# A change to a kernel

A Trainium2 kernel in Tile for eight cores. Each change is traced through the code before it is run; then its result is given, and at the end why.

## The reference

~~~python
import numpy as np
import jax
import jax.numpy as jnp
def _softmax(x, axis=-1):
    return jax.nn.softmax(x, axis=axis)
def _gelu(x):
    return jax.nn.gelu(x, approximate=True)
def _silu(x):
    return jax.nn.silu(x)
def _sigmoid(x):
    return jax.nn.sigmoid(x)
def _layernorm(x, axis=-1, eps=1e-05):
    m = jnp.mean(x, axis=axis, keepdims=True)
    v = jnp.var(x, axis=axis, keepdims=True)
    return (x - m) / jnp.sqrt(v + eps)
def _scatter_add(tgt, idx, src, axis=0):
    return tgt.at[idx].add(src)
def _segment_sum(src, seg, n):
    return jax.ops.segment_sum(src, seg, n)
kernel_name = 'mk_prb_d1_jaxref_r8_b42707'
def setup_float32(seed: int=0):
    np.random.seed(seed)
    _w = jnp.asarray
    def _L0_attn_setup():
        import jax, jax.numpy as jnp
        import numpy as np
        B, T, D, R = (4, 256, 128, 32)
        key = jax.random.key(0)
        kx, ku = jax.random.split(key)
        x = jax.random.normal(kx, (B, T, D), dtype=jnp.float32)
        U = jax.random.normal(ku, (D, R), dtype=jnp.float32) * 0.05
        return {'x': x, 'U': U}
    _L0_attn_in = _L0_attn_setup()
    def _L0_ffn_setup():
        import jax, jax.numpy as jnp
        import numpy as np
        B, S, H = (4, 256, 128)
        E, K = (8, 2)
        I_R, I_S = (4 * H, 8 * H)
        CAP_FACTOR = 1.25
        SCALE = 1.0
        key = jax.random.key(0)
        ks = jax.random.split(key, 9)
        std = 0.02
        return {'x': jax.random.normal(ks[0], (B, S, H), jnp.float32), 'router_w': std * jax.random.normal(ks[1], (E, H), jnp.float32), 'rg': std * jax.random.normal(ks[2], (E, H, I_R), jnp.float32), 'ru': std * jax.random.normal(ks[3], (E, H, I_R), jnp.float32), 'rd': std * jax.random.normal(ks[4], (E, I_R, H), jnp.float32), 'sg': std * jax.random.normal(ks[5], (H, I_S), jnp.float32), 'su': std * jax.random.normal(ks[6], (H, I_S), jnp.float32), 'sd': std * jax.random.normal(ks[7], (I_S, H), jnp.float32)}
    _L0_ffn_in = _L0_ffn_setup()
    _d = {'L0_attn_x': _L0_attn_in['x'], 'L0_attn_U': _L0_attn_in['U'], 'L0_ffn_router_w': _L0_ffn_in['router_w'], 'L0_ffn_rg': _L0_ffn_in['rg'], 'L0_ffn_ru': _L0_ffn_in['ru'], 'L0_ffn_rd': _L0_ffn_in['rd'], 'L0_ffn_sg': _L0_ffn_in['sg'], 'L0_ffn_su': _L0_ffn_in['su'], 'L0_ffn_sd': _L0_ffn_in['sd']}
    _x0 = _d['L0_attn_x']
    _d['L0_attn_x'] = jax.random.normal(jax.random.fold_in(jax.random.key(0), 1), (4, 512, 128), dtype=_x0.dtype)
    del _x0
    return _d
def reference_float32(L0_attn_x, L0_attn_U, L0_ffn_router_w, L0_ffn_rg, L0_ffn_ru, L0_ffn_rd, L0_ffn_sg, L0_ffn_su, L0_ffn_sd):
    def _L0_attn_ref(x, U):
        import jax, jax.numpy as jnp
        import numpy as np
        B, T, D, R = (4, 256, 128, 32)
        y = jnp.einsum('btd,dr->btr', x, U)
        n = jnp.sum(y * y, axis=-1)
        cross = jnp.einsum('btr,bjr->btj', y, y)
        dist_sq = n[:, :, None] + n[:, None, :] - 2.0 * cross
        attn = jax.nn.softmax(-dist_sq, axis=-1)
        return jnp.einsum('btj,bjd->btd', attn, x)
    def _L0_ffn_ref(x, router_w, rg, ru, rd, sg, su, sd):
        import jax, jax.numpy as jnp
        import numpy as np
        B, S, H = (4, 256, 128)
        E, K = (8, 2)
        I_R, I_S = (4 * H, 8 * H)
        CAP_FACTOR = 1.25
        SCALE = 1.0
        b, s, h = x.shape
        T = b * s
        capacity = max(int(CAP_FACTOR * T / E), 1)
        xf = x.reshape(T, h)
        eps = jnp.finfo(x.dtype).eps
        xn = xf * jax.lax.rsqrt(jnp.mean(xf * xf, axis=-1, keepdims=True) + eps)
        logits = xn @ router_w.T
        probs = jax.nn.softmax(logits, axis=-1)
        topk_p, topk_i = jax.lax.top_k(probs, K)
        rw = topk_p / jnp.sum(topk_p, axis=-1, keepdims=True)
        one_hot = jax.nn.one_hot(topk_i, E, dtype=x.dtype)
        mask = one_hot.sum(1)
        wdense = (one_hot * rw[..., None]).sum(1)
        sel = mask.T.astype(bool)
        order = jnp.argsort(~sel, axis=1, stable=True)
        dispatch = order[:, :capacity]
        count = sel.sum(axis=1)
        valid = (jnp.arange(capacity)[None, :] < count[:, None]).astype(x.dtype)
        xg = xf[dispatch]
        gate = jax.nn.silu(jnp.einsum('ech,ehi->eci', xg, rg))
        up = jnp.einsum('ech,ehi->eci', xg, ru)
        eout = jnp.einsum('eci,eih->ech', gate * up, rd)
        w = jnp.take_along_axis(wdense.T, dispatch, axis=1)
        contrib = eout * (w * valid)[..., None]
        routed = jnp.zeros_like(xf).at[dispatch.reshape(-1)].add(contrib.reshape(-1, h))
        shared = jax.nn.silu(x @ sg) * (x @ su) @ sd
        return shared + SCALE * routed.reshape(b, s, h)
    x = L0_attn_x
    xn = _layernorm(x, axis=-1)
    x = x + _L0_attn_ref(xn, L0_attn_U) + _L0_ffn_ref(xn, L0_ffn_router_w, L0_ffn_rg, L0_ffn_ru, L0_ffn_rd, L0_ffn_sg, L0_ffn_su, L0_ffn_sd)
    return x
_drawn_inputs = setup_float32
def setup_float32(seed=0):
    import zlib
    import numpy as np
    out = dict(_drawn_inputs(seed))
    spreads = {}
    factors = {'L0_attn_U': 8.0,
     'L0_ffn_router_w': 8.0,
     'L0_ffn_rg': 8.0,
     'L0_ffn_ru': 8.0,
     'L0_ffn_rd': 8.0,
     'L0_ffn_sg': 6.802,
     'L0_ffn_su': 6.762,
     'L0_ffn_sd': 6.765}
    for name, (base, spread) in spreads.items():
        noise = np.random.default_rng([zlib.crc32(name.encode()), seed]).standard_normal(out[name].shape)
        drawn = base * np.exp(spread * noise) if base else spread * noise
        out[name] = jnp.asarray(drawn.astype(out[name].dtype))
    for name, factor in factors.items():
        out[name] = (out[name] * factor).astype(out[name].dtype)
    return out
def setup_inputs():
    return {k: jnp.asarray(v).astype(jnp.bfloat16) for k, v in setup_float32(0).items()}
def reference(**inputs):
    out = reference_float32(**{k: v.astype(jnp.float32) for k, v in inputs.items()})
    return jax.tree.map(lambda v: v.astype(jnp.bfloat16), out)
~~~

## The kernel

This version passes the check below.

~~~python
import concourse.bass as bass
from concourse import mybir
A = mybir.AluOpType
F = mybir.ActivationFunctionType
AX = mybir.AxisListType
BF = mybir.dt.bfloat16
FH = mybir.dt.float16
FP = mybir.dt.float32
ENG = mybir.EngineType
CAP = 320
CHUNKS = [(0, 128), (128, 128), (256, 64)]
BIG = 1024.0
OFFMAX = 400.0
LN_EPS = 1e-5
RMS_EPS = 1.1920928955078125e-07
NR = 132
def input_shard_spec():
    return {
        "L0_attn_x": (("core_a", "core_b"), "hbm", None),
        "L0_ffn_rg": (("core_a", "core_b", "hbm"), None, None),
        "L0_ffn_ru": (("core_a", "core_b", "hbm"), None, None),
        "L0_ffn_rd": (("core_a", "core_b", "hbm"), None, None),
    }
def kernel(tc, ins, outs):
    nc = tc.nc
    with (
        tc.sbuf_pool(name="sb", bufs=1) as sb,
        tc.psum_pool(name="ps", bufs=1) as ps,
        tc.manual_schedule(engines={ENG.PE, ENG.Activation, ENG.DVE, ENG.Pool, ENG.SP}),
    ):
        body(tc, nc, sb, ps, ins, outs)
def body(tc, nc, sb, ps, ins, outs):
    V, G, T, SC = nc.vector, nc.gpsimd, nc.tensor, nc.scalar
    x_d = ins["L0_attn_x"][:, :, :].rearrange("a t h -> (a t) h")
    out_d = outs[0][:, :, :].flatten_outer_dims().rearrange("(r i q j) h -> i q r (j h)", r=8, i=2, j=2)
    def S(shape, dtype, name):
        return sb.tile(shape, dtype, name=name)
    def P(shape, dtype, name, bank):
        return ps.tile(shape, dtype, name=name, tag=bank, bufs=1)
    x = S([128, 2, 128], BF, "x")
    nc.sync.dma_start(out=x[:], in_=x_d.rearrange("(i p) h -> p i h", i=2))
    SC.preload_act_table(F.Sqrt)
    rwt = S([128, 8], BF, "rwt")
    with nc.allow_non_contiguous_dma("2 KB"):
        SC.dma_start(out=rwt[:], in_=ins["L0_ffn_router_w"][:, :].rearrange("e h -> h e"))
    rg = S([128, 512], BF, "rg")
    nc.sync.dma_start(out=rg[:], in_=ins["L0_ffn_rg"][:, :, :].rearrange("e h i -> h (e i)"))
    ru = S([128, 512], BF, "ru")
    nc.sync.dma_start(out=ru[:], in_=ins["L0_ffn_ru"][:, :, :].rearrange("e h i -> h (e i)"))
    sg = S([128, 1024], BF, "sg")
    nc.sync.dma_start(out=sg[:], in_=ins["L0_ffn_sg"][:, :])
    su = S([128, 1024], BF, "su")
    nc.sync.dma_start(out=su[:], in_=ins["L0_ffn_su"][:, :])
    u = S([128, 32], BF, "u")
    nc.sync.dma_start(out=u[:], in_=ins["L0_attn_U"][:, :])
    rd = S([128, 4, 128], BF, "rd")
    sd = S([128, 8, 128], BF, "sd")
    ones_b = S([128, 128], BF, "ones_b")
    V.memset(ones_b[:], 1.0)
    wz = S([128, 512], BF, "wz")
    V.memset(wz[:], 0.0)
    xw_all = S([128, 8, 2 * NR], BF, "xw_all")
    V.memset(xw_all[:].rearrange("p r (i f) -> p r i f", i=2)[:, :, :, 1:2], 1.0)
    kq_all = S([128, 8, 256], BF, "kq_all")
    kq_all = S([32, 8, 256], BF, "kq_all")
    pid_v = V.partition_id()
    ident = S([128, 128], BF, "ident")
    G.affine_select(out=ident[:], in_=ones_b[:], pattern=[[-1, 128]], compare_op=A.is_equal,
                    fill=0.0, base=0, channel_multiplier=1)
    tri_i = S([128, 128], BF, "tri_i")
    G.affine_select(out=tri_i[:], in_=ones_b[:], pattern=[[1, 128]], compare_op=A.is_ge,
                    fill=0.0, base=0, channel_multiplier=-1)
    rot = S([128, 128], BF, "rot")
    G.affine_select(out=rot[:], in_=ones_b[:], pattern=[[-1, 128]], compare_op=A.is_equal,
                    fill=0.0, base=-1, channel_multiplier=1)
    G.affine_select(out=rot[:, 0:127], in_=rot[:, 0:127], pattern=[[0, 127]], compare_op=A.is_ge,
                    fill=-1.0, base=-1, channel_multiplier=1)
    pint = S([128, 1], mybir.dt.int32, "pint")
    G.iota(pint[:], [[0, 1]], base=0, channel_multiplier=1)
    tri_b = S([128, 128], BF, "tri_b")
    V.scalar_tensor_tensor(tri_b[:], ident[:], BIG - 1.0, tri_i[:], A.mult, A.add)
    V.tensor_scalar(pint[:], pint[:], 15, None, A.bitwise_and)
    eps2 = S([128, 2], FP, "eps2")
    V.memset(eps2[:, 0:1], LN_EPS)
    V.memset(eps2[:, 1:2], RMS_EPS * LN_EPS)
    before = S([128, 16, 16], BF, "before")
    V.memset(before[:, 8:16], 0.0)
    cap16 = S([128, 16], FP, "cap16")
    V.memset(cap16[:], float(CAP))
    offi = S([128, 17], mybir.dt.int32, "offi")
    V.memset(offi[:, 0:1], 0)
    ks = S([128, 512], BF, "ks")
    qt = S([128, 256], BF, "qt")
    SC.copy(qt[:], wz[:, 0:256])
    SC.copy(ks[:], wz[:])
    SC.activation(ks[32:64], wz[32:64], F.Copy, bias=-1.0)
    xgb = S([128, 256], BF, "xgb")
    V.memset(xgb[:, 192:256], 0.0)
    eh = [S([128, 4, 128], BF, f"eh{k}") for k in range(3)]
    V.memset(eh[2][:, :, 64:128], 0.0)
    pwarm = P([128, 512], FP, "pwarm", "b")
    def warm(n, cols=128):
        for _ in range(n):
            T.matmul(pwarm[:, 0:cols], lhsT=ones_b[:], rhs=wz[:, 0:cols], start=True, stop=True)
    msg = S([128, 32], BF, "msg")
    msg_all = S([128, 8, 32], BF, "msg_all")
    xw = S([128, 2 * NR], BF, "xw")
    xn = xw[:].rearrange("p (i f) -> p i f", i=2)
    xn_all = xw_all[:].rearrange("p r (i f) -> p r i f", i=2)
    cw = S([128, 16], BF, "cw")
    cw_all = S([128, 8, 16], BF, "cw_all")
    nk = S([128, 2], FP, "nk")
    nk_all = S([128, 8, 2], FP, "nk_all")
    eo = [S([n, 128], BF, f"eo{k}") for k, (_, n) in enumerate(CHUNKS)]
    eo_all = [S([128, n // 16, 128], BF, f"eo_all{k}") for k, (_, n) in enumerate(CHUNKS)]
    fin = S([128, 2, 128], BF, "fin")
    fin_d = S([128, 8, 2, 128], BF, "fin_d")
    pf = S([128, 1], FP, "pf")
    V.tensor_copy(pf[:], pint[:])
    pid_t = T.partition_id()
    warm(2, 384)
    warm(1, 256)
    shared = [msg_all[:], xw_all[:], cw_all[:], kq_all[:], nk_all[:]] + [t[:] for t in eo_all] + [fin_d[0:64], fin_d[64:128]]
    with tc.collective(replica_groups=[list(range(8))], shared_outs=shared, sems=11) as cc:
        s_msg, s_xa, s_xb, s_xc, s_kq, s_nk, s_e0, s_e1, s_e2, s_f0, s_f1 = cc.sems
        s_e = [s_e0, s_e1, s_e2]
        iota_c = S([128, 128, 4], BF, "iota_c")
        G.iota(iota_c[:], [[1, 128], [0, 4]], base=1, channel_multiplier=0,
               allow_small_or_imprecise_dtypes=True)
        cidx = S([128, 20], FP, "cidx")
        G.iota(cidx[:], [[16, 20]], base=int(BIG), channel_multiplier=0, allow_small_or_imprecise_dtypes=True)
        em = S([128, 2, 8], BF, "em")
        G.affine_select(out=em[:], in_=ones_b[:, 0:16].rearrange("p (i e) -> p i e", i=2), pattern=[[0, 2], [-16, 8]],
                        compare_op=A.is_ge, fill=0.0, base=0, channel_multiplier=1)
        G.affine_select(out=em[:], in_=em[:], pattern=[[0, 2], [16, 8]],
                        compare_op=A.is_ge, fill=0.0, base=15, channel_multiplier=-1)
        def bcast(dst, src, sem):
            n = cc.remote_dma_broadcast_einops(dst, src, remote_sem=sem, repeat="R p f -> S p R f")
            cc.wait_inc(sem, n, acquire=[dst])
        pxt = P([128, 2, 128], BF, "pxt", "g0")
        for i in range(2):
            T.transpose(pxt[:, i], x[:, i], ident[:])
        warm(2)
        pws = P([128, 8], FP, "pws", "g2")
        T.matmul(pws[:], lhsT=ones_b[:], rhs=rwt[:], start=True, stop=True)
        xt = S([128, 2, 128], BF, "xt")
        SC.copy(xt[:], pxt[:])
        warm(2)
        st = S([128, 2, 6], FP, "st")
        mv = S([128, 2, 2], FP, "mv")
        for i in range(2):
            V.bn_stats(st[:, i], x[:, i])
        for i in range(2):
            V.bn_aggr(mv[:, i], st[:, i])
        sq = S([128, 4], FP, "sq")
        SC.activation(sq[:, 0:2], mv[:, :, 1], F.Sqrt, bias=eps2[:, 0:1])
        SC.activation(sq[:, 2:4], mv[:, :, 1], F.Sqrt, scale=1.0 + RMS_EPS, bias=eps2[:, 1:2])
        SC.preload_act_table(F.Silu)
        rs = S([128, 4], FP, "rs")
        pl = P([128, 2, 8], FP, "pl", "a")
        for i in range(2):
            T.matmul(pl[:, i], lhsT=xt[:, i], rhs=rwt[:], start=True, stop=True)
        warm(1)
        prg = P([128, 512], FP, "prg", "s0")
        T.matmul(prg[:], lhsT=rot[:], rhs=rg[:], start=True, stop=True)
        pru = P([128, 512], FP, "pru", "s1")
        T.matmul(pru[:], lhsT=rot[:], rhs=ru[:], start=True, stop=True)
        corr = S([128, 2, 8], FP, "corr")
        V.tensor_tensor(corr[:], pws[:].unsqueeze(1).to_broadcast([128, 2, 8]),
                        mv[:, :, 0:1].to_broadcast([128, 2, 8]), A.mult)
        lg = S([128, 2, 8], FP, "lg")
        m8 = S([128, 2, 8], FP, "m8")
        def layernorm(i):
            V.tensor_scalar(xn[:, i, 2:130], x[:, i], mv[:, i, 0:1], rs[:, i:i + 1], A.subtract, A.mult)
        V.reciprocal(rs[:, 0:2], sq[:, 0:2])
        V.tensor_tensor(lg[:], pl[:], corr[:], A.subtract)
        layernorm(0)
        bcast(xw_all[:, :, 2:130], xw[:, 2:130], s_xa)
        for i in range(2):
            V.max(m8[:, i], lg[:, i])
        V.reciprocal(rs[:, 2:4], sq[:, 2:4])
        sel = S([128, 2, 8], BF, "sel")
        V.tensor_tensor(sel[:], lg[:], m8[:, :, 1:2].to_broadcast([128, 2, 8]), A.is_ge)
        pp = P([128, 2, 8], FP, "pp", "g3")
        T.matmul(pp[:], lhsT=tri_i[:], rhs=sel[:], start=True, stop=True)
        pc = P([128, 16], FP, "pc", "g2")
        T.matmul(pc[:], lhsT=ones_b[:], rhs=sel[:].rearrange("p i e -> p (i e)"), start=True, stop=True)
        sm = S([128, 2], FP, "sm")
        zb = S([128, 2], FP, "zb")
        V.tensor_tensor(sm[:], m8[:, :, 0], m8[:, :, 1], A.add)
        layernorm(1)
        V.scalar_tensor_tensor(zb[:], sm[:], -0.5, rs[:, 2:4], A.mult, A.mult)
        V.tensor_tensor(msg[:, 0:16].rearrange("p (i e) -> p i e", i=2), pp[:], sel[:], A.mult)
        V.tensor_copy(msg[:, 16:32], pc[:])
        bcast(msg_all[:], msg[:], s_msg)
        bcast(xw_all[:, :, NR + 2:NR + 130], xw[:, NR + 2:NR + 130], s_xb)
        pxn = P([128, 2, 128], BF, "pxn", "g1")
        for i in range(2):
            T.transpose(pxn[:, i], xn[:, i, 2:130], ident[:])
        xnt = S([128, 256], BF, "xnt")
        V.tensor_copy(xnt[:], pxn[:].rearrange("p i t -> p (i t)"))
        pk = P([128, 256], FP, "pk", "a")
        rep = S([128, 2, 8, 16], BF, "rep")
        V.tensor_copy(rep[:], sel[:].unsqueeze(3).to_broadcast([128, 2, 8, 16]))
        reps = [rep[:, i].rearrange("p e b -> p (e b)") for i in range(2)]
        th = S([128, 2, 8], FP, "th")
        for i in range(2):
            SC.activation(th[:, i], lg[:, i], F.Tanh, scale=rs[:, 2 + i:3 + i], bias=zb[:, i:i + 1])
        V.tensor_scalar(cw[:], th[:].rearrange("p i e -> p (i e)"), 0.5, 0.5, A.mult, A.add)
        V.memset(rd[:, 0, 0:1], 0.0)
        bcast(cw_all[:], cw[:], s_xc)
        G.tensor_scalar(cidx[:], cidx[:], pf[:], None, A.add)
        G.tensor_copy(before[:, 0:8], em[:].rearrange("p i e -> p (i e)").unsqueeze(1).to_broadcast([128, 8, 16]))
        pid_g = G.partition_id()
        nc.sync.dma_start(out=rd[:], in_=ins["L0_ffn_rd"][:, :, :].rearrange("e (p k) h -> p (e k) h", k=4))
        nc.sync.dma_start(out=sd[:], in_=ins["L0_ffn_sd"][:, :].rearrange("(p k) h -> p k h", k=8))
        hs = [S([128, 2, 256], BF, f"hs{c}") for c in range(4)]
        sgs = [S([128, 2, 256], BF, f"sgs{c}") for c in range(4)]
        pus, pgs = [None] * 4, [None] * 4
        def shared_g(c, bank, js=(0, 1)):
            if 0 in js:
                pgs[c] = P([128, 2, 256], FP, f"pg{c}", bank)
            for j in js:
                T.matmul(pgs[c][:, j], lhsT=sg[:, 2 * c + j::8], rhs=xnt[:], start=True, stop=True)
        def shared_u(c, bank, js=(0, 1)):
            if 0 in js:
                pus[c] = P([128, 2, 256], FP, f"pu{c}", bank)
            for j in js:
                T.matmul(pus[c][:, j], lhsT=su[:, 2 * c + j::8], rhs=xnt[:], start=True, stop=True)
        def shared_silu(c):
            SC.activation(sgs[c][:], pgs[c][:], F.Silu)
        def shared_up(c):
            sus = S([128, 2, 256], BF, f"sus{c}")
            SC.copy(sus[:], pus[c][:])
            pus[c] = sus
        def shared_mult(c, eng):
            eng.tensor_tensor(hs[c][:], sgs[c][:], pus[c][:], A.mult)
        pyb = P([128, 320], FP, "pyb", "b")
        py, pyt = pyb[0:32, 0:256], pyb[:, 256:320].rearrange("p (i d) -> p i d", i=2)
        T.matmul(py, lhsT=u[:], rhs=xnt[:], start=True, stop=True)
        for i in range(2):
            T.matmul(pyt[:, i], lhsT=xnt[:, i * 128:(i + 1) * 128], rhs=u[:], start=True, stop=True)
        T.matmul(pk[:, 0:128], lhsT=reps[0], rhs=tri_b[:], start=True, stop=True)
        T.matmul(pk[:, 128:256], lhsT=reps[0], rhs=ones_b[:], start=True, stop=False)
        T.matmul(pk[:, 128:256], lhsT=reps[1], rhs=tri_b[:], start=False, stop=True)
        shared_g(0, "g0")
        rgd = S([128, 512], BF, "rgd")
        SC.copy(rgd[:], prg[:])
        SC.copy(qt[0:32], py)
        yt = S([128, 2, 32], BF, "yt")
        SC.copy(yt[:], pyt)
        SC.activation(qt[32:64], py, F.Square, scale=0.5 ** 0.5)
        shared_silu(0)
        shared_u(0, "g1")
        shared_up(0)
        shared_g(1, "g2")
        shared_silu(1)
        shared_u(1, "g3")
        shared_up(1)
        qc = S([128, 2, 8, 2], BF, "qc")
        for j in (1, 0):
            V.tensor_copy(qc[:, j], msg_all[:].rearrange("p r (k i e) -> p k r i e", k=2, i=2)[:, j, :, :, bass.ds(pid_v, 1)]
                          .rearrange("p r i o -> p r (i o)"))
        V.tensor_tensor_scan(offi[:, 1:17], qc[:, 1].rearrange("p r i -> p (r i)"), cap16[:], 0.0, A.add, A.min)
        oh = S([128, 128, 16], BF, "oh")
        def dispatch_onehot(h):
            V.tensor_tensor(oh[:, :, 4 * h:4 * h + 4], iota_c[:],
                            qc[:, 0, 2 * h:2 * h + 2].rearrange("p r i -> p (r i)").unsqueeze(1).to_broadcast([128, 128, 4]),
                            A.is_equal)
        dispatch_onehot(0)
        V.tensor_copy(xn_all[:, :, :, 130], cw_all[:].rearrange("p r (i e) -> p r i e", i=2)
                      [:, :, :, bass.ds(pid_v, 1)].rearrange("p r i o -> p r (i o)"))
        dispatch_onehot(1)
        dispatch_onehot(2)
        posx = S([128, 4, 256], FH, "posx")
        V.tensor_copy(posx[:, 0], pk[:])
        dispatch_onehot(3)
        shared_u(2, "b", (0,))
        pxg = P([128, CAP + 128], FP, "pxg", "s0")
        T.matmul(pxg[:], lhsT=ones_b[:], rhs=wz[:, 0:CAP + 128], start=True, stop=False)
        _, first = nc.values_load_multi_w_load_instructions(
            offi[0:1, 0:16], engines=(ENG.PE,), min_val=0, max_val=CAP,
            skip_runtime_bounds_check_because="sums of counts, capped by the min above")
        bcast(kq_all[:], qt[0:32], s_kq)
        ysq = S([128, 2, 32], FP, "ysq")
        G.tensor_tensor(ysq[:], yt[:], yt[:], A.mult)
        kb_g = (pid_g // 2) * 2
        shared_mult(0, G)
        G.tensor_copy(ks[0:32], kq_all[:, bass.ds(kb_g, 2)].rearrange("p r t -> p (r t)"))
        shared_mult(1, G)
        rud = S([128, 512], BF, "rud")
        V.tensor_copy(rud[:], pru[:])
        thr = S([128, 20], FP, "thr")
        V.tensor_reduce(nk[:], ysq[:], AX.X, A.add, negate=True)
        cnt = S([128, 8, 16], FP, "cnt")
        off = S([128, 1], FP, "off")
        V.scalar_tensor_tensor(cnt[:], msg_all[:, :, 16:32], 1.0, before[:, bass.ds(8 - pid_v, 8)], A.mult, A.mult,
                               accum_out=off[:])
        V.tensor_scalar(off[:], off[:], OFFMAX, -1.0, A.min, A.mult)
        for g in range(1, 4):
            V.tensor_scalar(posx[:, g], posx[:, 0], -32.0 * g, None, A.add)
        V.tensor_scalar(thr[:], cidx[:], off[:], None, A.add)
        bcast(nk_all[:], nk[:], s_nk)
        for t in range(16):
            T.matmul(pxg[:, bass.ds(first[t], 128)], lhsT=xn_all[:, t // 2, t % 2, 3:131], rhs=oh[:, :, t],
                     start=False, stop=(t == 15))
            if t == 3:
                shared_u(2, "b", (1,))
            if t in (5, 7):
                shared_g(3, "g0", (t // 7,))
            if t in (9, 11):
                shared_g(2, "a", (t // 11,))
            if t == 13:
                shared_u(3, "g1", (0,))
        shared_u(3, "g1", (1,))
        shared_up(2)
        xga = S([128, 128], BF, "xga")
        xgt = [xga[:], xgb[:, 0:128], xgb[:, 128:192]]
        SC.copy(xga[:], pxg[:, 0:128])
        V.tensor_copy(xgb[:, 0:192], pxg[:, 128:320])
        shared_silu(2)
        shared_mult(2, G)
        nb = S([128, 4], FP, "nb")
        G.tensor_copy(nb[:].rearrange("p (r i) -> p r i", i=2), nk_all[:, bass.ds(kb_g, 2)])
        eg = [S([128, 4, n], BF, f"eg{k}") for k, (_, n) in enumerate(CHUNKS)]
        wv = S([128, 3], FP, "wv")
        pe, peg, peu = [None] * 3, [None] * 3, [None] * 3
        def gate_up(k, bg, bu):
            c0, n = CHUNKS[k]
            if bg == bu:
                both = P([128, 2, 4, n], FP, f"pegu{k}", bg)
                peg[k], peu[k] = both[:, 0], both[:, 1]
            else:
                peg[k] = P([128, 4, n], FP, f"peg{k}", bg)[:]
                peu[k] = P([128, 4, n], FP, f"peu{k}", bu)[:]
            for j in range(4):
                T.matmul(peg[k][:, j], lhsT=rgd[:, j::4], rhs=xgt[k], start=True, stop=True)
            for j in range(4):
                T.matmul(peu[k][:, j], lhsT=rud[:, j::4], rhs=xgt[k], start=True, stop=True)
        def silu(k):
            SC.activation(eg[k][:], peg[k], F.Silu)
        def mult(k):
            V.tensor_tensor(eh[k][:, :, 0:CHUNKS[k][1]], eg[k][:], peu[k], A.mult)
        def weights():
            for k in range(3):
                T.matmul(pw[:, k:k + 1], lhsT=(xga[:], xgb[:, 0:128], xgb[:, 128:256])[k], rhs=ident[:, 127:128],
                         start=True, stop=True)
        def down(k, bank):
            n = CHUNKS[k][1]
            pe[k] = P([128, 128], FP, f"pe{k}", bank)
            for j in range(4):
                T.matmul(pe[k][:], lhsT=eh[k][:, j], rhs=rd[:, j], start=(j == 0), stop=(j == 3))
        def send(k):
            n = CHUNKS[k][1]
            if k < 2:
                V.tensor_scalar(eo[k][:], pe[k][:], wv[:, k:k + 1], None, A.mult)
            else:
                SC.activation(eo[k][:], pe[k][0:n], F.Copy, scale=wv[0:n, k:k + 1])
            m = cc.remote_dma_broadcast_einops(eo_all[k][:], eo[k][:], remote_sem=s_e[k],
                                               repeat="R (a b) f -> S (R b) a f", sizes={"b": 16})
            cc.wait_inc(s_e[k], m, acquire=[eo_all[k][:]])
        po = [None, None]
        def shared_down(ks, tiles):
            for i in tiles:
                if 0 in ks:
                    po[i] = P([128, 128], FP, f"po{i}", ("b", "a")[i])
                for k in ks:
                    T.matmul(po[i][:], lhsT=hs[k // 2][:, k % 2, 128 * i:128 * i + 128], rhs=sd[:, k], start=(k == 0), stop=False)
        kb = (pid_t // 2) * 2
        pr = S([128, 4, 256], BF, "pr")
        pscs = []
        def scores(c, bank):
            psc = P([128, 2, 256], FP, f"psc{c}", bank)
            for j in range(2):
                T.matmul(psc[:, j], lhsT=ks[:, (2 * c + j) * 128:(2 * c + j + 1) * 128], rhs=qt[:], start=True, stop=True)
            pscs.append(psc)
        def attn_exp(c, j):
            SC.activation(pr[:, 2 * c + j], pscs[c][:, j], F.Exp, scale=2.0, bias=nb[:, 2 * c + j:2 * c + j + 1])
        gate_up(0, "g2", "g3")
        pw = P([128, 3], FP, "pw", "s1")
        silu(0)
        gate_up(1, "a", "s0")
        weights()
        mult(0)
        V.tensor_copy(wv[:], pw[:])
        shared_down(range(4), (0,))
        gate_up(2, "g2", "g2")
        silu(1)
        silu(2)
        shared_silu(3)
        shared_up(3)
        shared_mult(3, G)
        SC.preload_act_table(F.Exp)
        mult(1)
        down(0, "s1")
        send(0)
        shared_down(range(4), (1,))
        mult(2)
        down(1, "s0")
        send(1)
        scores(0, "g0")
        scores(1, "s1")
        down(2, "g3")
        attn_exp(0, 0)
        send(2)
        attn_exp(0, 1)
        attn_exp(1, 0)
        attn_exp(1, 1)
        shared_down(range(4, 8), (0, 1))
        gk = [S([128, n // 16, 256], BF, f"gk{k}") for k, (_, n) in enumerate(CHUNKS)]
        def combine_onehot(k):
            c0, n = CHUNKS[k]
            for j in range(2):
                V.tensor_scalar(gk[k][:, j::2], posx[:, 0:n // 32], thr[:, c0 // 16 + j:c0 // 16 + j + 1], None, A.is_equal)
        def combine(k, i):
            na = CHUNKS[k][1] // 16
            for a in range(na):
                T.matmul(po[i][:], lhsT=gk[k][:, a, 128 * i:128 * i + 128], rhs=eo_all[k][:, a], start=False,
                         stop=(k == 2 and a == na - 1))
        for k in range(3):
            combine_onehot(k)
        combine(0, 0)
        combine(0, 1)
        pav = P([128, 2, 129], FP, "pav", "g2")
        for i in range(2):
            for j in range(4):
                T.matmul(pav[:, i], lhsT=pr[:, j, 128 * i:128 * i + 128],
                         rhs=xn_all[:, bass.ds(kb + j // 2, 1), j % 2, 1:130].rearrange("p r h -> p (r h)"),
                         start=(j == 0), stop=(j == 3))
        for i in range(2):
            combine(1, i)
            combine(2, i)
        rinv = S([128, 2], FP, "rinv")
        av = S([128, 2, 128], FP, "av")
        V.reciprocal(rinv[:], pav[:, :, 0])
        for i in range(2):
            V.scalar_tensor_tensor(av[:, i], pav[:, i, 1:129], rinv[:, i:i + 1], x[:, i], A.mult, A.add)
        for i in range(2):
            V.tensor_tensor(fin[:, i], av[:, i], po[i][:], A.add)
            dst = fin_d[64 * i:64 * i + 64]
            n = cc.remote_dma_broadcast_einops(dst, fin[:, i], remote_sem=(s_f0, s_f1)[i], repeat="R (q j) f -> S q R j f", sizes={"j": 2})
            cc.wait_inc((s_f0, s_f1)[i], n, acquire=[dst])
    for i in range(2):
        nc.sync.dma_start(out=out_d[i], in_=fin_d[64 * i:64 * i + 64].rearrange("q r j h -> q r (j h)"))
~~~

## The check

Each version is built for the chip and then run in the instruction-level simulator with its race detector on. The run must end, and the outputs must be finite and agree with the reference within bounds. A version can fail by a data race, a semaphore race, a deadlock, NaN or inf, wrong values, a read of memory that it has not written, or a refusal by the build. The simulator fills memory that was never written with NaN and refuses most reads of bytes that still belong to an earlier tile. Tile gives a tile its slot at its first write; tiles of one tag take their slots in the order in which the code first writes them, while other ready work may be reordered; a deadlock over slots is found when the kernel is built. The race detector takes semaphore waits and drains, with what follows from them, as order. Queue order serves between TensorE's matmuls and transposes, except in the row-tile case below; on another engine it does not order a compute instruction's write after an earlier compute instruction's read, whatever the distance. It also counts as data races, when nothing orders them, two engines on one PSUM bank and 32-partition quadrant, reads included; two matmuls from different row tiles of one tiling mode into one bank and quadrant; and two Pool instructions in which different Q7 cores both read or both write the same 16 partitions, the cores being counted from each operand's start partition. A wait on an engine's compute instruction covers its earlier compute instructions. Most reads of SBUF or PSUM bytes last written under another tensor's name are refused, padding included.

## Change 1, to the kernel above

~~~diff
--- before.py
+++ after.py
@@ -8,7 +8,7 @@
 FP = mybir.dt.float32
 ENG = mybir.EngineType
 CAP = 320
-CHUNKS = [(0, 128), (128, 128), (256, 64)]
+CHUNKS = [(0, 64), (64, 128), (192, 128)]
 BIG = 1024.0
 OFFMAX = 400.0
 LN_EPS = 1e-5
@@ -94,10 +94,10 @@
     SC.copy(qt[:], wz[:, 0:256])
     SC.copy(ks[:], wz[:])
     SC.activation(ks[32:64], wz[32:64], F.Copy, bias=-1.0)
-    xgb = S([128, 256], BF, "xgb")
-    V.memset(xgb[:, 192:256], 0.0)
+    xga = S([128, 128], BF, "xga")
+    V.memset(xga[:, 64:128], 0.0)
     eh = [S([128, 4, 128], BF, f"eh{k}") for k in range(3)]
-    V.memset(eh[2][:, :, 64:128], 0.0)
+    V.memset(eh[0][:, :, 64:128], 0.0)
     pwarm = P([128, 512], FP, "pwarm", "b")
     def warm(n, cols=128):
         for _ in range(n):
@@ -207,7 +207,6 @@
         for i in range(2):
             SC.activation(th[:, i], lg[:, i], F.Tanh, scale=rs[:, 2 + i:3 + i], bias=zb[:, i:i + 1])
         V.tensor_scalar(cw[:], th[:].rearrange("p i e -> p (i e)"), 0.5, 0.5, A.mult, A.add)
-        V.memset(rd[:, 0, 0:1], 0.0)
         bcast(cw_all[:], cw[:], s_xc)
         G.tensor_scalar(cidx[:], cidx[:], pf[:], None, A.add)
         G.tensor_copy(before[:, 0:8], em[:].rearrange("p i e -> p (i e)").unsqueeze(1).to_broadcast([128, 8, 16]))
@@ -256,7 +255,6 @@
         shared_g(1, "g2")
         shared_silu(1)
         shared_u(1, "g3")
-        shared_up(1)
         qc = S([128, 2, 8, 2], BF, "qc")
         for j in (1, 0):
             V.tensor_copy(qc[:, j], msg_all[:].rearrange("p r (k i e) -> p k r i e", k=2, i=2)[:, j, :, :, bass.ds(pid_v, 1)]
@@ -268,16 +266,16 @@
                             qc[:, 0, 2 * h:2 * h + 2].rearrange("p r i -> p (r i)").unsqueeze(1).to_broadcast([128, 128, 4]),
                             A.is_equal)
         dispatch_onehot(0)
+        pxg = P([128, CAP + 128], FP, "pxg", "s0")
+        T.matmul(pxg[:], lhsT=ones_b[:], rhs=wz[:, 0:CAP + 128], start=True, stop=False)
+        T.matmul(pxg[:, CAP + 127:], lhsT=xn_all[:, 0, 0, 2:130], rhs=ones_b[:, 0:1], start=False, stop=False)
         V.tensor_copy(xn_all[:, :, :, 130], cw_all[:].rearrange("p r (i e) -> p r i e", i=2)
                       [:, :, :, bass.ds(pid_v, 1)].rearrange("p r i o -> p r (i o)"))
-        dispatch_onehot(1)
-        dispatch_onehot(2)
+        V.memset(rd[:, 0, 0:1], 0.0)
+        for h in range(1, 4):
+            dispatch_onehot(h)
         posx = S([128, 4, 256], FH, "posx")
         V.tensor_copy(posx[:, 0], pk[:])
-        dispatch_onehot(3)
-        shared_u(2, "b", (0,))
-        pxg = P([128, CAP + 128], FP, "pxg", "s0")
-        T.matmul(pxg[:], lhsT=ones_b[:], rhs=wz[:, 0:CAP + 128], start=True, stop=False)
         _, first = nc.values_load_multi_w_load_instructions(
             offi[0:1, 0:16], engines=(ENG.PE,), min_val=0, max_val=CAP,
             skip_runtime_bounds_check_because="sums of counts, capped by the min above")
@@ -287,20 +285,17 @@
         kb_g = (pid_g // 2) * 2
         shared_mult(0, G)
         G.tensor_copy(ks[0:32], kq_all[:, bass.ds(kb_g, 2)].rearrange("p r t -> p (r t)"))
-        shared_mult(1, G)
         rud = S([128, 512], BF, "rud")
         V.tensor_copy(rud[:], pru[:])
-        thr = S([128, 20], FP, "thr")
-        V.tensor_reduce(nk[:], ysq[:], AX.X, A.add, negate=True)
+        def shift_keys(g):
+            V.tensor_scalar(posx[:, g], posx[:, 0], -32.0 * g, None, A.add)
+        shift_keys(1)
+        shift_keys(2)
         cnt = S([128, 8, 16], FP, "cnt")
         off = S([128, 1], FP, "off")
-        V.scalar_tensor_tensor(cnt[:], msg_all[:, :, 16:32], 1.0, before[:, bass.ds(8 - pid_v, 8)], A.mult, A.mult,
-                               accum_out=off[:])
-        V.tensor_scalar(off[:], off[:], OFFMAX, -1.0, A.min, A.mult)
-        for g in range(1, 4):
-            V.tensor_scalar(posx[:, g], posx[:, 0], -32.0 * g, None, A.add)
-        V.tensor_scalar(thr[:], cidx[:], off[:], None, A.add)
-        bcast(nk_all[:], nk[:], s_nk)
+        thr = S([128, 20], FP, "thr")
+        shared_u(2, "b", (0,))
+        T.matmul(pxg[:, CAP + 127:], lhsT=xn_all[:, 0, 1, 2:130], rhs=ones_b[:, 0:1], start=False, stop=False)
         for t in range(16):
             T.matmul(pxg[:, bass.ds(first[t], 128)], lhsT=xn_all[:, t // 2, t % 2, 3:131], rhs=oh[:, :, t],
                      start=False, stop=(t == 15))
@@ -308,20 +303,18 @@
                 shared_u(2, "b", (1,))
             if t in (5, 7):
                 shared_g(3, "g0", (t // 7,))
-            if t in (9, 11):
-                shared_g(2, "a", (t // 11,))
-            if t == 13:
-                shared_u(3, "g1", (0,))
-        shared_u(3, "g1", (1,))
+            if t in (10, 13):
+                shared_g(2, "a", (t // 13,))
+        shared_u(3, "g1")
         shared_up(2)
-        xga = S([128, 128], BF, "xga")
-        xgt = [xga[:], xgb[:, 0:128], xgb[:, 128:192]]
-        SC.copy(xga[:], pxg[:, 0:128])
-        V.tensor_copy(xgb[:, 0:192], pxg[:, 128:320])
+        shared_silu(3)
+        xgb = S([128, 256], BF, "xgb")
+        xgt = [xga[:, 0:64], xgb[:, 0:128], xgb[:, 128:256]]
+        SC.copy(xga[:, 0:64], pxg[:, 0:64])
+        V.tensor_copy(xgb[:], pxg[:, 64:320])
         shared_silu(2)
+        shared_mult(1, V)
         shared_mult(2, G)
-        nb = S([128, 4], FP, "nb")
-        G.tensor_copy(nb[:].rearrange("p (r i) -> p r i", i=2), nk_all[:, bass.ds(kb_g, 2)])
         eg = [S([128, 4, n], BF, f"eg{k}") for k, (_, n) in enumerate(CHUNKS)]
         wv = S([128, 3], FP, "wv")
         pe, peg, peu = [None] * 3, [None] * 3, [None] * 3
@@ -352,7 +345,7 @@
                 T.matmul(pe[k][:], lhsT=eh[k][:, j], rhs=rd[:, j], start=(j == 0), stop=(j == 3))
         def send(k):
             n = CHUNKS[k][1]
-            if k < 2:
+            if k == 2:
                 V.tensor_scalar(eo[k][:], pe[k][:], wv[:, k:k + 1], None, A.mult)
             else:
                 SC.activation(eo[k][:], pe[k][0:n], F.Copy, scale=wv[0:n, k:k + 1])
@@ -360,11 +353,11 @@
                                                repeat="R (a b) f -> S (R b) a f", sizes={"b": 16})
             cc.wait_inc(s_e[k], m, acquire=[eo_all[k][:]])
         po = [None, None]
-        def shared_down(ks, tiles):
+        def shared_down(steps, tiles):
             for i in tiles:
-                if 0 in ks:
+                if 0 in steps:
                     po[i] = P([128, 128], FP, f"po{i}", ("b", "a")[i])
-                for k in ks:
+                for k in steps:
                     T.matmul(po[i][:], lhsT=hs[k // 2][:, k % 2, 128 * i:128 * i + 128], rhs=sd[:, k], start=(k == 0), stop=False)
         kb = (pid_t // 2) * 2
         pr = S([128, 4, 256], BF, "pr")
@@ -376,37 +369,40 @@
             pscs.append(psc)
         def attn_exp(c, j):
             SC.activation(pr[:, 2 * c + j], pscs[c][:, j], F.Exp, scale=2.0, bias=nb[:, 2 * c + j:2 * c + j + 1])
-        gate_up(0, "g2", "g3")
-        pw = P([128, 3], FP, "pw", "s1")
+        pw = P([128, 3], FP, "pw", "g3")
+        gate_up(0, "g2", "b")
         silu(0)
-        gate_up(1, "a", "s0")
+        mult(0)
+        gate_up(1, "g0", "s0")
+        silu(1)
         weights()
-        mult(0)
         V.tensor_copy(wv[:], pw[:])
-        shared_down(range(4), (0,))
-        gate_up(2, "g2", "g2")
-        silu(1)
+        V.scalar_tensor_tensor(cnt[:], msg_all[:, :, 16:32], 1.0, before[:, bass.ds(8 - pid_v, 8)], A.mult, A.mult,
+                               accum_out=off[:])
+        gate_up(2, "a", "s1")
+        shared_up(3)
+        mult(1)
+        V.tensor_reduce(nk[:], ysq[:], AX.X, A.add, negate=True)
+        V.tensor_scalar(off[:], off[:], OFFMAX, -1.0, A.min, A.mult)
+        bcast(nk_all[:], nk[:], s_nk)
+        shift_keys(3)
+        V.tensor_scalar(thr[:], cidx[:], off[:], None, A.add)
+        down(0, "g2")
+        send(0)
         silu(2)
-        shared_silu(3)
-        shared_up(3)
         shared_mult(3, G)
+        scores(0, "g0")
+        scores(1, "g1")
+        down(1, "g3")
+        send(1)
         SC.preload_act_table(F.Exp)
-        mult(1)
-        down(0, "s1")
-        send(0)
-        shared_down(range(4), (1,))
-        mult(2)
-        down(1, "s0")
-        send(1)
-        scores(0, "g0")
-        scores(1, "s1")
-        down(2, "g3")
-        attn_exp(0, 0)
-        send(2)
-        attn_exp(0, 1)
-        attn_exp(1, 0)
-        attn_exp(1, 1)
-        shared_down(range(4, 8), (0, 1))
+        nb = S([128, 4], FP, "nb")
+        G.tensor_copy(nb[:].rearrange("p (r i) -> p r i", i=2), nk_all[:, bass.ds(kb_g, 2)])
+        shared_down(range(6), (0, 1))
+        shared_down(range(6, 8), (0, 1))
+        for c in range(2):
+            for j in range(2):
+                attn_exp(c, j)
         gk = [S([128, n // 16, 256], BF, f"gk{k}") for k, (_, n) in enumerate(CHUNKS)]
         def combine_onehot(k):
             c0, n = CHUNKS[k]
@@ -417,25 +413,27 @@
             for a in range(na):
                 T.matmul(po[i][:], lhsT=gk[k][:, a, 128 * i:128 * i + 128], rhs=eo_all[k][:, a], start=False,
                          stop=(k == 2 and a == na - 1))
-        for k in range(3):
-            combine_onehot(k)
+        combine_onehot(0)
+        mult(2)
+        down(2, "s0")
+        combine_onehot(1)
+        send(2)
+        combine_onehot(2)
         combine(0, 0)
         combine(0, 1)
-        pav = P([128, 2, 129], FP, "pav", "g2")
-        for i in range(2):
+        combine(1, 0)
+        combine(1, 1)
+        rinv = S([128, 2], FP, "rinv")
+        av = S([128, 2, 128], FP, "av")
+        for i in range(2):
+            pav = P([128, 129], FP, f"pav{i}", ("g2", "g3")[i])
             for j in range(4):
-                T.matmul(pav[:, i], lhsT=pr[:, j, 128 * i:128 * i + 128],
+                T.matmul(pav[:], lhsT=pr[:, j, 128 * i:128 * i + 128],
                          rhs=xn_all[:, bass.ds(kb + j // 2, 1), j % 2, 1:130].rearrange("p r h -> p (r h)"),
                          start=(j == 0), stop=(j == 3))
-        for i in range(2):
-            combine(1, i)
             combine(2, i)
-        rinv = S([128, 2], FP, "rinv")
-        av = S([128, 2, 128], FP, "av")
-        V.reciprocal(rinv[:], pav[:, :, 0])
-        for i in range(2):
-            V.scalar_tensor_tensor(av[:, i], pav[:, i, 1:129], rinv[:, i:i + 1], x[:, i], A.mult, A.add)
-        for i in range(2):
+            V.reciprocal(rinv[:, i:i + 1], pav[:, 0:1])
+            V.scalar_tensor_tensor(av[:, i], pav[:, 1:129], rinv[:, i:i + 1], x[:, i], A.mult, A.add)
             V.tensor_tensor(fin[:, i], av[:, i], po[i][:], A.add)
             dst = fin_d[64 * i:64 * i + 64]
             n = cc.remote_dma_broadcast_einops(dst, fin[:, i], remote_sem=(s_f0, s_f1)[i], repeat="R (q j) f -> S q R j f", sizes={"j": 2})
~~~

### Trace

1. Hunks in order.
 - `CHUNKS` becomes 64/128/128 at offsets 0, 64, 192.
 - `xga` is allocated early with `xga[:, 64:128]` zeroed, and `eh[0]` takes the zero padding instead of `eh[2]`.
 - `V.memset(rd[:, 0, 0:1], 0.0)` leaves its place before `bcast(cw_all...)`.
 - `shared_up(1)` is removed, so `pus[1]` stays a PSUM tile in bank g3.
 - `pxg` (s0) opens earlier. Two one-column matmuls into column 447 are added. The `rd` memset reappears after the copy into `xn_all[..., 130]`.
 - `shift_keys(3)`, `cnt`, `off`, `thr`, `nk` and `nb` move later. `shared_u(2)`, `shared_g(2)`, `shared_u(3)` and `shared_silu(3)` are regrouped.
 - `xgb` is allocated late. `shared_mult(1, V)` replaces the Pool one.
 - `send` swaps which chunk uses VectorE. `shared_down` renames its parameter.
 - Banks become peg0 g2, peu0 b, peg1 g0, peu1 s0, peg2 a, peu2 s1, pw g3, pe0 g2, pe1 g3, pe2 s0, psc g0/g1, pav0 g2 and pav1 g3.
 - The tail interleaves `mult(2)`, `down(2)`, `send(2)`, the combines and the attention output.

2. Chunk geometry. Do the indices follow the new `CHUNKS`? `c0 // 16` gives 0, 4, 12, and `thr` indices reach 13, inside 20. `gk[k][:, j::2]` has n/32 = 2, 4, 4 columns, and `posx[:, 0:n // 32]` matches with at most 4. `eo_all` middle sizes are 4, 8, 8. Slot 64 + 16a + b lies under threshold index 4 + a, which is right. 64 + 128 + 128 = 320 = `CAP`.

3. Padding for chunk 0. `weights()` uses `xga[:]` at 128 columns: 0:64 come from `SC.copy(xga[:, 0:64], pxg[:, 0:64])` and 64:128 from the memset. `xgb` is written in full (256 columns) by `V.tensor_copy(xgb[:], pxg[:, 64:320])`. `down(0)` reads `eh[0][:, j]` at 128 columns: `mult(0)` writes 0:64 and the memset 64:128. `send(0)` reads `pe[0][0:64]` with `wv[0:64, 0:1]`, while `eo[0]` has 64 partitions. No byte is read unwritten.

4. The added matmuls. `pxg[:, CAP + 127:]` is column 447 of 448. Is it ever consumed? The reads are 0:64 and 64:320, so no. The operands are `xn_all[:, 0, 0, 2:130]`, 128x128, and `ones_b[:, 0:1]`; both are BF and written. The flag is `start=False`, after the zero matmul wrote all 448 columns of `pxg`, so bits there are set and the product adds. The read of columns 2:130 is covered by the acquire on `xw_all[:, :, 2:130]`, and for i = 1 by `NR + 2:NR + 130`. Column 130, written by VectorE, lies outside both. The sends were issued before these PE instructions and need nothing later from PE, so there is no cycle.

5. Banks, each holder's last reader against the next first write.
 - g3: pu1 is read by `shared_mult(1, V)`, which precedes `weights()`. pw is read by the `wv` copy, before `down(1)`. pe1 is read by `send(1)`, before pav1.
 - b: pyb, then pu2 (read by `shared_up(2)`), then peu0 (`mult(0)`), then po0.
 - g0: pg3 is read by `shared_silu(3)`, now ahead of `gate_up(1)`; peg1 is read by `silu(1)`, before `scores(0)`.
 - g1: pu3 is read by `shared_up(3)`, before `scores(1)`.
 - a: pk is read by the `posx` copy, then pg2 at t = 10 and 13 is read by `shared_silu(2)`, then peg2 by `silu(2)`, then po1.
 - s0: prg (`rgd`), pxg (two copies), peu1 (`mult(1)`), pe2.
 - s1: pru (`rud`), peu2 (`mult(2)`).
 Every reader is issued before the next writer. peu1 is 4·128·4 = 2048 bytes, exactly one bank. Different tiles never share a live bank, so no two engines meet there.

6. Engine legality. `shared_mult(1, V)` takes `sgs[1]` from SBUF and `pu1` from PSUM: one PSUM tensor input, which the Trainium skill's PSUM page allows for VectorE. The Pool multiplies for c = 0, 2, 3 use SBUF copies made by `shared_up`; `shared_up(3)` comes before `shared_mult(3, G)`. Pool touches no PSUM.

7. Moved small values. `nk` reads `ysq` (Pool, earlier); `nb` is copied from `nk_all` before `attn_exp`. `off` is accumulated, then clamped, then `thr` is formed, all before `combine_onehot(0)`. `shift_keys(3)` precedes `combine_onehot(1)`, the first user of `posx[:, 3]`; chunk 0 needs only 0 and 1. Names resolve at call time.

8. Accumulation in po. `shared_down(range(6), (0, 1))` starts with k = 0, then 6 and 7 add, then combines 0, 1, 2 with the stop on the last. `hs[3]` is ready from Pool. The pav groups use their own banks. Sound.

9. The `rd` memset. What does it now overwrite? The load is `nc.sync.dma_start(out=rd[:], in_=ins["L0_ffn_rd"]...)`, placed just after `pid_g = G.partition_id()`. No hunk touches that line. Before the change the memset stood above it, so the DMA overwrote the zeros and the memset only held the load back. After the change it stands after `dispatch_onehot(0)` and the column-130 copy, far below the load. Tile follows program order for a write after a write: the memset waits for the DMA, then zeroes `rd[p, 0, 0]` on all 128 partitions. No later line writes `rd`.

10. Consequence. `down(k)` reads `rhs=rd[:, j]`. For j = 0, column h = 0 is now zero, so the 128 intermediate rows i = 4p drop out of routed output channel 0, a quarter of its sum, for every expert and token. No padding trick covers it: the rotation that removes h = 0 concerns `rg` and `ru`, not `rd`.

11. Size. `rd` has a standard deviation of 0.02·8 = 0.16. Gate and up pre-activations are about 1.8, and their product after silu about 2, so an expert output is near sqrt(512)·2·0.16 ≈ 7. A missing quarter of the terms is about half of that, near 3.5 before the routing weight, and about 2 to 3 after two experts. The whole output is about 8. Channel 0 is off by about a third of its scale, far above bf16 rounding. Only 1 of 128 channels is hit, so over the whole tensor it is about 3 percent in norm; a very loose norm bound might miss it.

12. Weighing. Races, slots, bank order, reads and legality closed above. The memset after the load is ordered, so it is no race and no NaN; it gives finite wrong numbers on every schedule. The forecast is wrong values in output channel 0.

Verdict before the run: it gives wrong values (chance of passing: 8 in 100).

### Result

The version gave wrong values.

~~~text
AssertionError: relative error 2.673380e-02 > 2e-2
assert 0.02673380275681842 < 0.02
~~~

## Trying a fix

Step 9 found this fault; the message's relative error 2.673380e-02 against 2e-2 fits step 11's 3 percent. The repair must put both weight loads behind the moved `V.memset(rd[:, 0, 0:1], 0.0)`: restoring the memset's old place would undo the later hold, while dropping it would remove the hold.

~~~diff
--- before.py
+++ after.py
@@ -212,6 +212,4 @@
         G.tensor_copy(before[:, 0:8], em[:].rearrange("p i e -> p (i e)").unsqueeze(1).to_broadcast([128, 8, 16]))
         pid_g = G.partition_id()
-        nc.sync.dma_start(out=rd[:], in_=ins["L0_ffn_rd"][:, :, :].rearrange("e (p k) h -> p (e k) h", k=4))
-        nc.sync.dma_start(out=sd[:], in_=ins["L0_ffn_sd"][:, :].rearrange("(p k) h -> p k h", k=8))
         hs = [S([128, 2, 256], BF, f"hs{c}") for c in range(4)]
         sgs = [S([128, 2, 256], BF, f"sgs{c}") for c in range(4)]
@@ -273,4 +271,6 @@
                       [:, :, :, bass.ds(pid_v, 1)].rearrange("p r i o -> p r (i o)"))
         V.memset(rd[:, 0, 0:1], 0.0)
+        nc.sync.dma_start(out=rd[:], in_=ins["L0_ffn_rd"][:, :, :].rearrange("e (p k) h -> p (e k) h", k=4))
+        nc.sync.dma_start(out=sd[:], in_=ins["L0_ffn_sd"][:, :].rearrange("(p k) h -> p k h", k=8))
         for h in range(1, 4):
             dispatch_onehot(h)
~~~

The load of `rd` now follows the memset as a write after a write, so all 512 rows of channel 0 return before `down(0)`. `sd` keeps its place behind `rd` and is first read in `shared_down`. No space or semaphore count changes. The new risk is a wait on SP for `cw_all`, whose broadcasts are issued earlier, so no cycle forms. A second value error hidden below the first is possible but unlikely. Chance of passing: 92 in 100.

The patched version passed the check.

The pass confirms that a load behind the memset restores the values; the patched version was not run on a chip. The patch cures the fault and gives up the load's earlier start: it now waits for the copy into column 130. "The repair must put both weight loads behind" the memset is false: only the `rd` load needs it. Putting the memset back above the loads would also restore `rd`. Of the 512 rows of channel 0 that "return", only the 128 rows i = 4p had been zeroed.

## Why change 1 failed

The deciding rule is that the later of two ordered writes stays. It comes from the code's order and the language's dependency tracking. Before the change the load of `rd` was the later writer, so it overwrote the zeros and the memset could only hold the load back. A chip would give the same wrong column, since the program itself orders these writes.

The trace in hindsight. The forecast was right. Step 9 decided it, and step 10 followed it to output channel 0. Step 11's size estimate held, and its doubt that a very loose norm bound might miss the fault is settled by the failing run. The patched version keeps the added matmuls, new banks and new chunk order, and its pass bears out the conclusions of steps 2 to 8 for the check.

Step 5 leaves bank g2 out of its list, but its conclusion holds there too: pg1 is read by `shared_silu(1)` before `gate_up(0, "g2", "b")`, peg0 by `silu(0)` before `down(0, "g2")`, and pe0 by `send(0)` before pav0.

Step 5's reason for "no two engines meet there" is too short: distinct tiles do not keep apart two readers of one tile. `SC.copy(xga[:, 0:64], pxg[:, 0:64])` and `V.tensor_copy(xgb[:], pxg[:, 64:320])` read one bank from two engines. They do not collide because Tile puts accesses of two engines to one bank of a tile in order.

To carry over. When a dummy write that only delays a load is moved, check that the load still comes after it in program order; once below the load, the dummy write becomes the data that the matmuls read.
